# A change to a kernel

A Trainium2 kernel in raw Bass. Each change is traced through the code before it is run; then its result is given, and at the end why.

## The inputs

From the reference program:

~~~python
kernel_name = 'mk_dlrm_tower_d1_rec_r8_e823e0'
~~~

The reference program's inputs, by name, type and shape:

~~~text
r_dense_features: float32 [512, 128]
ids: int32 [512, 26]
tbl_0: float32 [12500, 128]
tbl_1: float32 [1250, 128]
tbl_2: float32 [125000, 128]
tbl_3: float32 [1000, 128]
tbl_4: float32 [12500, 128]
tbl_5: float32 [1250, 128]
tbl_6: float32 [1250, 128]
tbl_7: float32 [1000, 128]
tbl_8: float32 [12500, 128]
tbl_9: float32 [1000, 128]
tbl_10: float32 [1250, 128]
tbl_11: float32 [12500, 128]
tbl_12: float32 [1250, 128]
tbl_13: float32 [1250, 128]
tbl_14: float32 [1000, 128]
tbl_15: float32 [1000, 128]
tbl_16: float32 [1250, 128]
tbl_17: float32 [12500, 128]
tbl_18: float32 [1250, 128]
tbl_19: float32 [1250, 128]
tbl_20: float32 [12500, 128]
tbl_21: float32 [12500, 128]
tbl_22: float32 [1000, 128]
tbl_23: float32 [1000, 128]
tbl_24: float32 [1250, 128]
tbl_25: float32 [1250, 128]
W_top1: float32 [607, 512]
b_top1: float32 [512]
W_top2: float32 [512, 256]
b_top2: float32 [256]
W_top3: float32 [256, 1]
~~~

## The kernel

This version passes the check below.

~~~python
import concourse.bass as bass
from concourse import mybir
from concourse.alu_op_type import AluOpType as ALU
from contextlib import ExitStack
P = 128
BATCH, F, D = 512, 26, 128
H1, H2 = 512, 256
TILES = BATCH // P
TABLE_ROWS = [12500, 1250, 125000, 1000, 12500, 1250, 1250, 1000, 12500, 1000, 1250, 12500, 1250,
              1250, 1000, 1000, 1250, 12500, 1250, 1250, 12500, 12500, 1000, 1000, 1250, 1250]
ROWS = 1000
LOOKUPS = 6
ONEHOT = [f for f in range(F) if TABLE_ROWS[f] == ROWS][:LOOKUPS]
LATE_TILE = 2
GATHERED = [f for f in range(F) if f not in ONEHOT]
SLOT_FEATURE = [None] + ONEHOT + GATHERED
LATE_SLOT = len(ONEHOT)
SLOTS = len(SLOT_FEATURE)
WIDTH = 32
FIRST_GATHERED = 1 + len(ONEHOT)
FULL = ROWS // P
REST = ROWS - FULL * P
CHUNKS = FULL + 1
SPANS = [(slice(0, FULL), P), (FULL, REST)]
PARTS = 3
TABLE_SLOTS = 3
WARM_UP = 8
GROUP = 4
def groups_of(tile):
    slots = list(range(FIRST_GATHERED if tile >= LATE_TILE else LATE_SLOT, SLOTS))
    out, end = [], []
    if tile == TILES - 1:
        end = [[slots.pop()]]
    while slots:
        n = GROUP - (len(slots) % GROUP > 0)
        out.append(slots[:n])
        del slots[:n]
    return out + end
GROUPS = [groups_of(c) for c in range(TILES)]
def lookup_columns(t):
    return slice(LATE_TILE * P if 1 + t == LATE_SLOT else 0, BATCH)
QUAD = 4
QUADS = P // QUAD
UNIT = 4
UNITS = QUADS // UNIT
MOVING = SLOTS - 1
CUTS = [(0, 1, 1), (1, 3, 4), (4, 3, 7), (7, 3, 10), (10, 4, 14), (14, 4, 18), (18, 4, 22), (22, 4, 26)]
CUT_CELL = [sum(n * w for _, n, w in CUTS[:cut]) for cut in range(len(CUTS) + 1)]
CHUNKS_OF_PAIRS = CUT_CELL[-1] // P
HIGH_CUTS, LOW_CUTS = [7, 6, 5], [4, 3, 2, 1, 0]
HIGH = CUTS[HIGH_CUTS[-1]][0]
def pair_row_places():
    def source(i, j):
        a, b = SLOT_FEATURE[i], SLOT_FEATURE[j]
        if a is None:
            return D + b
        a, b = min(a, b), max(a, b)
        return D + F + a * (F - 1) - a * (a - 1) // 2 + (b - a - 1)
    return [(CUT_CELL[cut] + (jj - first) * width + i, source(i, jj + 1))
            for cut, (first, n, width) in enumerate(CUTS)
            for jj in range(first, first + n) for i in range(jj + 1)]
def schedule():
    last = len(ONEHOT) - 1
    group = [[("group", c, g) for g in range(len(GROUPS[c]))] for c in range(TILES)]
    dots = [[("dots", c, u) for u in range(UNITS)] for c in range(TILES)]
    prepare = [("prepare", t, 0) for t in range(len(ONEHOT))]
    onehot = [("onehot", t, 0) for t in range(len(ONEHOT))]
    out = [prepare[0], prepare[1]]
    early = list(group[0])
    for t in range(last):
        out.append(onehot[t])
        if t + 2 < last:
            out.append(prepare[t + 2])
        if t == 0:
            out.append(("dense", 0, 0))
        else:
            out += early[:1]
            del early[:1]
        if t == 3:
            out.append(("fold", 0, 0))
    out += early
    for c in range(TILES):
        pack, pairs, hidden1, hidden2, score = (
            [(step, c, 0)] for step in ("pack", "pairs", "hidden1", "hidden2", "score"))
        scored = [("score", c - 1, 0)] if c else []
        out += dots[c]
        if c == TILES - 1:
            out += [("hidden1_dense", c, 0)] + pack + scored + pairs + hidden1 + hidden2 + score
            break
        g = group[c + 1]
        late = [onehot[last]] if c == LATE_TILE - 1 else []
        if c == TILES - 2:
            out += pack + scored + g[0:1] + late + pairs + g[1:3] + hidden1 + g[3:4] + hidden2 + g[4:]
        elif c:
            out += pack + scored + g[0:3] + pairs + g[3:4]
            if c == LATE_TILE - 2:
                out.append(prepare[last])
            out += hidden1 + g[4:] + late + hidden2
        else:
            out += pack + g[0:4] + pairs + g[4:5]
            if c == LATE_TILE - 2:
                out.append(prepare[last])
            out += hidden1 + g[5:] + hidden2
    return out
SCHEDULE = schedule()
LAST_TILE = TILES - 1
FEATURE_ITEMS = [s for s in SCHEDULE if s[0] in ("onehot", "group")]
def is_early_lookup(item):
    return item[0] == "onehot" and lookup_columns(item[1]).start == 0
RING = 3
RING_ITEMS = [s for s in FEATURE_ITEMS if not is_early_lookup(s)]
EARLY_LOOKUPS = [s for s in FEATURE_ITEMS if is_early_lookup(s)]
def evacuator(item):
    kind, c, g = item
    if kind == "onehot" or c == 0 and kind == "group":
        return "scalar"
    return "vector" if g % 2 else "scalar"
def evacuations(items):
    return {who: sum(evacuator(x) == who for x in items) for who in ("vector", "scalar")}
def last_user(item):
    line = EARLY_LOOKUPS if item in EARLY_LOOKUPS else RING_ITEMS
    n = line.index(item) - RING
    if n < 0:
        return None
    who = evacuator(line[n])
    return who, evacuations(FEATURE_ITEMS[:FEATURE_ITEMS.index(line[n]) + 1])[who]
def before(item):
    return evacuations([x for x in SCHEDULE[:SCHEDULE.index(item)] if x in FEATURE_ITEMS])
def dlrm_tower(nc, ids_dram, dense_dram, onehot_ids_dram, tables, w1_dram, w2_dram, small_dram, out):
    F32, BF16, F16, I32 = mybir.dt.float32, mybir.dt.bfloat16, mybir.dt.float16, mybir.dt.int32
    ACT = mybir.ActivationFunctionType
    ctx = ExitStack()
    with ctx:
        def sb(name, shape, dt):
            return ctx.enter_context(nc.sbuf_tensor(name, shape, dt))
        def sem(name):
            return ctx.enter_context(nc.semaphore(name))
        nt = len(ONEHOT)
        ids = sb("ids", [P, TILES * F], I32)
        gathered = sb("gathered", [P, TILES, SLOTS - LATE_SLOT, D], F32)
        ident = sb("ident", [P, P], F32)
        row_id = sb("row_id", [P, CHUNKS], F32)
        id_words = sb("id_words", [P, 2, BATCH], I32)
        id_half = sb("id_half", [P, 2, BATCH], F16)
        table = sb("table", [P, TABLE_SLOTS, CHUNKS, D], F32)
        rest = sb("rest", [P, 2, CHUNKS, D], F32)
        low = sb("low", [P, 2, CHUNKS, D], BF16)
        hot = sb("hot", [P, 2, CHUNKS, BATCH], BF16)
        feat = sb("feat", [P, BATCH, WIDTH], F32)
        dense_t = sb("dense_t", [P, BATCH], F32)
        dots = sb("dots", [P, 2, MOVING, QUADS], F32)
        turned = sb("turned", [P, MOVING, WIDTH], F32)
        packed = sb("packed", [P, CHUNKS_OF_PAIRS * P], F32)
        pairs = sb("pairs", [P, 2, CHUNKS_OF_PAIRS, P], F32)
        h1 = sb("h1", [P, H1 // P, BATCH], F32)
        h2 = sb("h2", [P, H2 // P, BATCH], F32)
        w1 = sb("w1", [P, CHUNKS_OF_PAIRS + 2, H1], F32)
        w1_dense = sb("w1_dense", [P, H1], F32)
        w2 = sb("w2", [P, H1 // P, H2], F32)
        small = sb("small", [P, 8], F32)
        y = sb("y", [1, BATCH], F32)
        ring = [ctx.enter_context(nc.psum_tensor(f"ring{i}", [P, 512], F32)) for i in range(RING)]
        dot_banks = [ctx.enter_context(nc.psum_tensor(f"dots{i}", [P, 512], F32)) for i in range(RING)]
        bank_a = ctx.enter_context(nc.psum_tensor("bank_a", [P, 512], F32))
        bank_b = ctx.enter_context(nc.psum_tensor("bank_b", [P, 512], F32))
        ids_in, dense_in, small_in, w1_in, w2_in = (sem(n) for n in (
            "ids_in", "dense_in", "small_in", "w1_in", "w2_in"))
        ident_made, rows_made, ident_zero = sem("ident_made"), sem("rows_made"), sem("ident_zero")
        id_words_in = [sem(f"id_words_in{i}") for i in range(2)]
        id_half_made = sem("id_half_made")
        hot_made = sem("hot_made")
        table_in = [sem(f"table_in{i}") for i in range(TABLE_SLOTS)]
        rest_made, low_made = sem("rest_made"), sem("low_made")
        gather_in = [[sem(f"gather_in{c}_{g}") for g in range(len(GROUPS[c]))] for c in range(TILES)]
        ring_full, lookup_full = sem("ring_full"), sem("lookup_full")
        feat_put = {"vector": sem("feat_put_vector"), "scalar": sem("feat_put_scalar")}
        pads_zero, dense_put = sem("pads_zero"), sem("dense_put")
        dots_full = sem("dots_full")
        dots_put = {"vector": sem("dots_put_vector"), "scalar": sem("dots_put_scalar")}
        turned_made = sem("turned_made")
        packed_put = {"vector": sem("packed_put_vector"), "scalar": sem("packed_put_scalar")}
        w1_dense_made = sem("w1_dense_made")
        STAGES = ("pairs", "hidden1", "hidden2")
        a_full = {s: sem(f"{s}_a_full") for s in STAGES}
        b_full = {s: sem(f"{s}_b_full") for s in STAGES}
        a_put = {s: sem(f"{s}_a_put") for s in STAGES}
        b_put = {s: sem(f"{s}_b_put") for s in STAGES}
        score_full, score_put, stored = sem("score_full"), sem("score_put"), sem("stored")
        block = ctx.enter_context(nc.Block())
        @block.sync
        def _(sp):
            sp.dma_start(ids[:, :], ids_dram).then_inc(ids_in, 16)
            def load_ids(t):
                if t >= 2:
                    sp.wait_ge(id_half_made, t - 1)
                sp.dma_start(id_words[:, t % 2, :],
                             onehot_ids_dram[t:t + 1, :].broadcast_to([P, BATCH])).then_inc(id_words_in[t % 2], 16)
            def load_table(t):
                if t >= TABLE_SLOTS:
                    sp.wait_ge(rest_made, t - TABLE_SLOTS + 1)
                    sp.wait_ge(lookup_full, t - TABLE_SLOTS + 1)
                src = tables[ONEHOT[t]]
                sp.dma_start(table[:, t % TABLE_SLOTS, 0:FULL, :],
                             src[0:FULL * P, :].rearrange("(p n) d -> p n d", n=FULL)).then_inc(table_in[t % TABLE_SLOTS], 16)
                sp.dma_start(table[0:REST, t % TABLE_SLOTS, FULL, :], src[FULL * P:ROWS, :]).then_inc(table_in[t % TABLE_SLOTS], 16)
            load_ids(0)
            load_table(0)
            sp.dma_start(dense_t[:, :], dense_dram).then_inc(dense_in, 16)
            load_ids(1)
            load_table(1)
            load_ids(2)
            load_table(2)
            sp.dma_start(w1[:, :, :], w1_dram).then_inc(w1_in, 16)
            for t in range(3, nt):
                load_ids(t)
                load_table(t)
            sp.dma_start(small[:, :], small_dram).then_inc(small_in, 16)
            sp.dma_start(w2[:, :, :], w2_dram.rearrange("(k p) n -> p k n", p=P)).then_inc(w2_in, 16)
            sp.wait_ge(score_put, TILES)
            sp.dma_start(out, y[0:1, :]).then_inc(stored, 16)
            sp.wait_ge(stored, 16)
        @block.gpsimd
        def _(pool):
            nc.gpsimd.memset(ident[:, :], 0.0).then_inc(ident_zero, 1)
            pool.wait_ge(ident_zero, 1)
            nc.gpsimd.affine_select(out=ident[:, :], in_=ident[:, :], compare_op=ALU.not_equal, fill=1.0,
                                    base=0, pattern=[[-1, P]], channel_multiplier=1).then_inc(ident_made, 1)
            nc.gpsimd.iota(row_id[:, 0:FULL], pattern=[[1, FULL]], base=0, channel_multiplier=FULL,
                           allow_small_or_imprecise_dtypes=True).then_inc(rows_made, 1)
            nc.gpsimd.iota(row_id[:, FULL:CHUNKS], pattern=[[1, 1]], base=FULL * P, channel_multiplier=1,
                           allow_small_or_imprecise_dtypes=True).then_inc(rows_made, 1)
            pool.wait_ge(ids_in, 16)
            for c in range(TILES):
                for g, slots in enumerate(GROUPS[c]):
                    for s in slots:
                        f = SLOT_FEATURE[s]
                        nc.gpsimd.indirect_dma_start(
                            out=gathered[:, c, s - LATE_SLOT, :], out_offset=None, in_=tables[f],
                            in_offset=bass.IndirectOffsetOnAxis(ap=ids[:, c * F + f:c * F + f + 1], axis=0),
                        ).then_inc(gather_in[c][g], 16)
        def top_half(words):
            if len(words.shape) == 3:
                return words.bitcast(BF16).rearrange("p n (d half) -> p n d half", half=2)[:, :, :, 1]
            return words.bitcast(BF16).rearrange("p (d half) -> p d half", half=2)[:, :, 1]
        def feature_bank(item):
            if item in EARLY_LOOKUPS:
                n = EARLY_LOOKUPS.index(item)
                return dot_banks[n % RING], lookup_full, n + 1
            n = RING_ITEMS.index(item)
            return ring[n % RING], ring_full, n + 1
        def hidden_banks(c):
            return (bank_a, bank_b) if c < LAST_TILE else (ring[0], ring[1])
        def score_bank(c):
            return {LAST_TILE - 1: ring[2], LAST_TILE: ring[1]}.get(c, bank_b)
        def put_features(engine, copy, item):
            kind, c, g = item
            bank, full, count = feature_bank(item)
            engine.wait_ge(full, count)
            if kind == "onehot":
                cols = lookup_columns(c)
                last = copy(feat[:, cols, 1 + c].rearrange("p (c q k) -> p c k q", q=QUADS, k=QUAD),
                            bank[:, cols].rearrange("p (c k q) -> p c k q", k=QUAD, q=QUADS))
            else:
                s, w = GROUPS[c][g][0], len(GROUPS[c][g])
                last = copy(feat[:, c * P:(c + 1) * P, s:s + w].rearrange("p (q k) s -> p k q s", k=QUAD),
                            bank[:, 0:w * P].rearrange("p (s k q) -> p k q s", s=w, k=QUAD))
            last.then_inc(feat_put[evacuator(item)], 1)
        def put_dots(engine, copy, c, u, quarters, who):
            n = c * UNITS + u
            engine.wait_ge(dots_full, n + 1)
            if c >= 2 and u == 0:
                engine.wait_ge(turned_made, 2 * (c - 1))
            src = dot_banks[n % RING][:, :].rearrange("p (q m) -> p q m", q=UNIT)
            for k in quarters:
                part = slice(WIDTH * k, WIDTH * (k + 1))
                last = copy(dots[part, c % 2, 0:MOVING, UNIT * u:UNIT * (u + 1)],
                            src[part, :, k * MOVING:(k + 1) * MOVING].rearrange("p q m -> p m q"))
            last.then_inc(dots_put[who], 1)
        def pack(engine, copy, c, cuts, who):
            if c:
                engine.wait_ge(b_full["pairs"], c)
            for cut in cuts:
                first, n, width = CUTS[cut]
                cells = packed[:, CUT_CELL[cut]:CUT_CELL[cut + 1]].rearrange("p (j i) -> p j i", i=width)
                copy(cells, turned[:, first:first + n, 0:width]).then_inc(packed_put[who], 1)
        @block.scalar
        def _(act):
            def relu(dst, src, bias):
                return nc.scalar.activation(dst, src, ACT.Relu, bias=bias)
            for item in SCHEDULE:
                kind, c, g = item
                if kind == "prepare":
                    act.wait_ge(id_words_in[c % 2], 16 * (c // 2 + 1))
                    if c >= 2:
                        act.wait_ge(hot_made, CHUNKS * (c - 1))
                    nc.scalar.copy(id_half[:, c % 2, :], id_words[:, c % 2, :]).then_inc(id_half_made, 1)
                elif kind == "dense":
                    act.wait_ge(dense_in, 16)
                    nc.scalar.copy(feat[:, :, 0].rearrange("p (c q k) -> p c k q", q=QUADS, k=QUAD),
                                   dense_t[:, :].rearrange("p (c k q) -> p c k q", k=QUAD, q=QUADS)).then_inc(dense_put, 1)
                elif item in FEATURE_ITEMS and evacuator(item) == "scalar":
                    put_features(act, nc.scalar.copy, item)
                elif kind == "dots":
                    put_dots(act, nc.scalar.copy, c, g, (0, 1), "scalar")
                elif kind == "pack":
                    act.wait_ge(turned_made, 2 * c + 1)
                    pack(act, nc.scalar.copy, c, HIGH_CUTS, "scalar")
                elif kind == "pairs":
                    act.wait_ge(a_full["pairs"], c + 1)
                    nc.scalar.copy(pairs[:, c % 2, 2, :], bank_a[:, 0:P]).then_inc(a_put["pairs"], 1)
                elif kind == "hidden1":
                    act.wait_ge(a_full["hidden1"], c + 1)
                    act.wait_ge(small_in, 16)
                    for n in range(2):
                        last = relu(h1[:, n, c * P:(c + 1) * P], hidden_banks(c)[0][:, n * P:(n + 1) * P], small[:, n:n + 1])
                    last.then_inc(a_put["hidden1"], 1)
        @block.vector
        def _(dve):
            def relu(dst, src, bias):
                return nc.vector.tensor_scalar(dst, src, bias, 0.0, ALU.add, ALU.max)
            nc.vector.memset(feat[:, :, SLOTS:WIDTH], 0.0).then_inc(pads_zero, 1)
            for item in SCHEDULE:
                kind, c, g = item
                if kind == "prepare":
                    dve.wait_ge(id_half_made, c + 1)
                    if c == 0:
                        dve.wait_ge(rows_made, 2)
                    if c >= 2:
                        dve.wait_ge(lookup_full, c - 1)
                    cols = lookup_columns(c)
                    for n in range(CHUNKS):
                        k = P if n < FULL else REST
                        nc.vector.tensor_scalar(hot[0:k, c % 2, n, cols], id_half[0:k, c % 2, cols],
                                                row_id[0:k, n:n + 1], None, ALU.is_equal).then_inc(hot_made, 1)
                    dve.wait_ge(table_in[c % TABLE_SLOTS], 32 * (c // TABLE_SLOTS + 1))
                    for n, k in SPANS:
                        last = nc.vector.tensor_tensor(rest[0:k, c % 2, n, :], table[0:k, c % TABLE_SLOTS, n, :],
                                                       top_half(table[0:k, c % TABLE_SLOTS, n, :]), ALU.subtract)
                    last.then_inc(rest_made, 1)
                    dve.wait_ge(rest_made, c + 1)
                    for n, k in SPANS:
                        last = nc.vector.tensor_tensor(low[0:k, c % 2, n, :], rest[0:k, c % 2, n, :],
                                                       top_half(rest[0:k, c % 2, n, :]), ALU.subtract)
                    last.then_inc(low_made, 1)
                elif item in FEATURE_ITEMS and evacuator(item) == "vector":
                    put_features(dve, nc.vector.tensor_copy, item)
                elif kind == "dots":
                    put_dots(dve, nc.vector.tensor_copy, c, g, (2, 3), "vector")
                elif kind == "fold":
                    dve.wait_ge(w1_in, 16)
                    nc.vector.tensor_tensor(w1_dense[:, :], w1[:, CHUNKS_OF_PAIRS, :], w1[:, CHUNKS_OF_PAIRS + 1, :],
                                            ALU.add).then_inc(w1_dense_made, 1)
                elif kind == "pack":
                    dve.wait_ge(dots_put["scalar"], (c + 1) * UNITS)
                    dve.wait_ge(dots_put["vector"], (c + 1) * UNITS)
                    if c:
                        dve.wait_ge(packed_put["scalar"], c * len(HIGH_CUTS))
                        dve.wait_ge(packed_put["vector"], c * len(LOW_CUTS))
                    for part in (slice(HIGH, MOVING), slice(0, HIGH)):
                        nc.vector.transpose(turned[:, part, :], dots[:, c % 2, part, :]).then_inc(turned_made, 1)
                    dve.wait_ge(turned_made, 2 * c + 2)
                    pack(dve, nc.vector.tensor_copy, c, LOW_CUTS, "vector")
                elif kind == "pairs":
                    dve.wait_ge(b_full["pairs"], c + 1)
                    nc.vector.tensor_copy(pairs[:, c % 2, 0:2, :],
                                          bank_b[:, 0:2 * P].rearrange("p (n b) -> p n b", n=2)).then_inc(b_put["pairs"], 1)
                elif kind == "hidden1":
                    dve.wait_ge(b_full["hidden1"], c + 1)
                    dve.wait_ge(small_in, 16)
                    for n in range(2):
                        last = relu(h1[:, 2 + n, c * P:(c + 1) * P], hidden_banks(c)[1][:, n * P:(n + 1) * P],
                                    small[:, 2 + n:3 + n])
                    last.then_inc(b_put["hidden1"], 1)
                elif kind == "hidden2":
                    dve.wait_ge(a_full["hidden2"], c + 1)
                    for m in range(H2 // P):
                        last = relu(h2[:, m, c * P:(c + 1) * P], hidden_banks(c)[0][:, m * P:(m + 1) * P],
                                    small[:, 4 + m:5 + m])
                    last.then_inc(a_put["hidden2"], 1)
                elif kind == "score":
                    dve.wait_ge(score_full, c + 1)
                    nc.vector.tensor_copy(y[0:1, c * P:(c + 1) * P], score_bank(c)[0:1, 0:P]).then_inc(score_put, 1)
        @block.tensor
        def _(pe):
            def first_layer(c, n, dense_part, pairs_part):
                dst = hidden_banks(c)[n // 2][:, (n % 2) * P:(n % 2 + 1) * P]
                ns = slice(n * P, (n + 1) * P)
                if dense_part:
                    last = nc.tensor.matmul(dst, w1_dense[:, ns], dense_t[:, c * P:(c + 1) * P],
                                            start=pairs_part or n % 2 == 0, stop=False, skip_group_check=True)
                if pairs_part:
                    for chunk in range(CHUNKS_OF_PAIRS):
                        last = nc.tensor.matmul(dst, w1[:, chunk, ns], pairs[:, c % 2, chunk, :], start=False,
                                                stop=(chunk == CHUNKS_OF_PAIRS - 1), skip_group_check=True)
                return last
            pe.wait_ge(ident_made, 1)
            for _ in range(WARM_UP):
                nc.tensor.matmul(bank_a[:, 0:P], ident[:, :], ident[:, :], start=True, stop=True)
            for item in SCHEDULE:
                kind, c, g = item
                cols = slice(c * P, (c + 1) * P)
                if item in FEATURE_ITEMS:
                    bank, full, _ = feature_bank(item)
                    free = last_user(item)
                    if free:
                        pe.wait_ge(feat_put[free[0]], free[1])
                if kind == "onehot":
                    pe.wait_ge(table_in[c % TABLE_SLOTS], 32 * (c // TABLE_SLOTS + 1))
                    cols = lookup_columns(c)
                    for part in range(PARTS):
                        if part == 1:
                            pe.wait_ge(rest_made, c + 1)
                        if part == 2:
                            pe.wait_ge(low_made, c + 1)
                        for n in range(CHUNKS):
                            k = P if n < FULL else REST
                            if part == 0:
                                pe.wait_ge(hot_made, CHUNKS * c + n + 1)
                                weights = top_half(table[0:k, c % TABLE_SLOTS, n, :])
                            elif part == 1:
                                weights = top_half(rest[0:k, c % 2, n, :])
                            else:
                                weights = low[0:k, c % 2, n, :]
                            last = nc.tensor.matmul(bank[:, cols], weights, hot[0:k, c % 2, n, cols],
                                                    start=(part == 0 and n == 0),
                                                    stop=(part == PARTS - 1 and n == CHUNKS - 1))
                    last.then_inc(full, 1)
                elif kind == "group":
                    pe.wait_ge(gather_in[c][g], 16 * len(GROUPS[c][g]))
                    for n, s in enumerate(GROUPS[c][g]):
                        last = nc.tensor.transpose(bank[:, n * P:(n + 1) * P], gathered[:, c, s - LATE_SLOT, :],
                                                   ident[:, :])
                    last.then_inc(full, 1)
                elif kind == "dots":
                    n = c * UNITS + g
                    if g == 0:
                        for who, count in before(item).items():
                            if count:
                                pe.wait_ge(feat_put[who], count)
                        if c == 0:
                            pe.wait_ge(pads_zero, 1)
                            pe.wait_ge(dense_put, 1)
                    if n >= RING:
                        pe.wait_ge(dots_put["scalar"], n - RING + 1)
                        pe.wait_ge(dots_put["vector"], n - RING + 1)
                    for q in range(UNIT):
                        b = c * P + (g * UNIT + q) * QUAD
                        still = feat[:, b:b + QUAD, :].rearrange("p b s -> p (b s)")
                        last = nc.tensor.matmul(dot_banks[n % RING][:, q * P:q * P + QUAD * MOVING], still,
                                                feat[:, b:b + QUAD, 1:SLOTS], start=True, stop=True)
                    last.then_inc(dots_full, 1)
                elif kind == "pairs":
                    if c:
                        pe.wait_ge(a_put["hidden2"], c)
                    pe.wait_ge(packed_put["scalar"], len(HIGH_CUTS) * (c + 1))
                    nc.tensor.transpose(bank_a[:, 0:P], packed[:, 2 * P:3 * P], ident[:, :]).then_inc(a_full["pairs"], 1)
                    if c == LAST_TILE:
                        pe.wait_ge(b_put["hidden1"], c)
                    elif c:
                        pe.wait_ge(score_put, c)
                    nc.tensor.transpose(bank_b[:, P:2 * P], packed[:, P:2 * P], ident[:, :])
                    pe.wait_ge(packed_put["vector"], len(LOW_CUTS) * (c + 1))
                    nc.tensor.transpose(bank_b[:, 0:P], packed[:, 0:P], ident[:, :]).then_inc(b_full["pairs"], 1)
                elif kind == "hidden1_dense":
                    for n in range(H1 // P):
                        first_layer(c, n, True, False)
                elif kind == "hidden1":
                    if c == 0:
                        pe.wait_ge(w1_dense_made, 1)
                    pe.wait_ge(a_put["pairs"], c + 1)
                    pe.wait_ge(b_put["pairs"], c + 1)
                    for n in range(H1 // P):
                        last = first_layer(c, n, c < LAST_TILE, True)
                        if n == 1:
                            last.then_inc(a_full["hidden1"], 1)
                    last.then_inc(b_full["hidden1"], 1)
                elif kind == "hidden2":
                    if c == 0:
                        pe.wait_ge(w2_in, 16)
                    for half, put in enumerate((a_put, b_put)):
                        pe.wait_ge(put["hidden1"], c + 1)
                        for m in range(H2 // P):
                            for n in (2 * half, 2 * half + 1):
                                last = nc.tensor.matmul(hidden_banks(c)[0][:, m * P:(m + 1) * P],
                                                        w2[:, n, m * P:(m + 1) * P], h1[:, n, cols],
                                                        start=(m == 0 and n == 0), stop=(n == H1 // P - 1),
                                                        skip_group_check=True)
                    last.then_inc(a_full["hidden2"], 1)
                elif kind == "score":
                    pe.wait_ge(a_put["hidden2"], c + 1)
                    for m in range(H2 // P):
                        last = nc.tensor.matmul(score_bank(c)[0:1, 0:P], small[:, 6 + m:7 + m], h2[:, m, cols],
                                                start=(m == 0), stop=(m == H2 // P - 1))
                    last.then_inc(score_full, 1)
def kernel(**inputs):
    import numpy as np
    import concourse.bacc as bacc
    from concourse.bass_utils import run_bass_kernel_spmd as run
    x = {name: np.asarray(a) for name, a in inputs.items()}
    w1 = x["W_top1"]
    w1_tiles = np.zeros((P, CHUNKS_OF_PAIRS + 2, H1), w1.dtype)
    for cell, row in pair_row_places():
        w1_tiles[cell % P, cell // P] = w1[row]
    w1_tiles[:, CHUNKS_OF_PAIRS] = w1[0:D]
    w1_tiles[:, CHUNKS_OF_PAIRS + 1] = w1[w1.shape[0] - D:]
    small = np.concatenate([x["b_top1"].reshape(-1, P).T, x["b_top2"].reshape(-1, P).T,
                            x["W_top3"].reshape(-1, P).T], axis=1)
    arrays = {
        "ids": x["ids"].reshape(TILES, P, F).transpose(1, 0, 2).reshape(P, TILES * F),
        "dense": x["r_dense_features"].T,
        "onehot_ids": x["ids"].T[ONEHOT],
        "w1": w1_tiles, "w2": x["W_top2"], "small": small,
    }
    arrays.update({f"tbl_{f}": x[f"tbl_{f}"] for f in range(F)})
    arrays = {name: np.ascontiguousarray(a) for name, a in arrays.items()}
    nc = bacc.Bacc("TRN2", target_bir_lowering=False, num_devices=1)
    ap = {name: nc.dram_tensor("in_" + name, a.shape, mybir.dt.from_np(a.dtype), kind="ExternalInput").ap()
          for name, a in arrays.items()}
    out = nc.dram_tensor("scores", (BATCH, 1), mybir.dt.float32, kind="ExternalOutput").ap()
    dlrm_tower(nc, ap["ids"], ap["dense"], ap["onehot_ids"], [ap[f"tbl_{f}"] for f in range(F)],
               ap["w1"], ap["w2"], ap["small"], out.rearrange("b o -> o b"))
    result = run(nc, [{"in_" + name: a for name, a in arrays.items()}], core_ids=[0])
    return result.results[0]["scores"]
~~~

## The check

Each version is built for the chip and then run in the instruction-level simulator with its race detector on. The run must end, and the outputs must be finite and agree with the reference within bounds. A version can fail by a data race, a semaphore race, a deadlock, NaN or inf, wrong values, a read of memory that it has not written, or a refusal by the build. The simulator fills memory that was never written with NaN and refuses most reads of bytes that still belong to an earlier tile.

## Change 1, to the kernel above

~~~diff
--- before.py
+++ after.py
@@ -11,7 +11,7 @@
 ROWS = 1000
 LOOKUPS = 6
 ONEHOT = [f for f in range(F) if TABLE_ROWS[f] == ROWS][:LOOKUPS]
-LATE_TILE = 2
+LATE_TILE = 0
 GATHERED = [f for f in range(F) if f not in ONEHOT]
 SLOT_FEATURE = [None] + ONEHOT + GATHERED
 LATE_SLOT = len(ONEHOT)
~~~

### Trace

1. The diff has one hunk: `LATE_TILE = 2` becomes `0`. It feeds `groups_of`, `lookup_columns` and, through it, `is_early_lookup`, and the schedule tests `c == LATE_TILE - 1` and `c == LATE_TILE - 2`. Touched through these: gather groups and their `gather_in` semaphores, ring banks, lookups in `dot_banks`, and slot 6 of `feat`. No shape changes.

2. Constants. Tables of 1000 rows are features 3, 7, 9, 14, 15, 22, 23, so `ONEHOT` holds the first six. `LATE_SLOT` is 6, `FIRST_GATHERED` is 7, `SLOTS` is 27. Slot 6 therefore carries feature 22, lookup t = 5.

3. Groups. `range(FIRST_GATHERED if tile >= LATE_TILE else LATE_SLOT, SLOTS)` now gives slots 7..26 in every tile. Tiles 0 to 2 have 20 slots, five groups of 4. Tile 3 pops slot 26, leaving 19: one group of 3, four of 4, then the single slot, six groups. Formerly tiles 0 and 1 had 21 slots and gathered slot 6. No gather of slot 6 remains, so the lookup must supply it for all 512 columns.

4. Does the lookup do so? `lookup_columns(5)` is now `slice(0, 512)`, matching that intention. Its place in the schedule decides. The opening loop is `for t in range(last)` with last = 5: it emits `onehot` 0..4 and, through `t + 2 < last`, prepares 2..4 after the first two. The late items come from `late = [onehot[last]] if c == LATE_TILE - 1`, now c == -1, and `if c == LATE_TILE - 2: out.append(prepare[last])`, now c == -2. With c in 0..3 neither is ever true. Thus ("prepare", 5, 0) and ("onehot", 5, 0) are absent from `SCHEDULE`.

5. Does missing work stop any engine? SP still loads t = 5: `load_ids(5)` waits `id_half_made` >= 4, and prepares 0..4 raise it to 5. `load_table(5)` waits `rest_made` >= 3 and `lookup_full` >= 3; both reach 5. No wait on any engine asks for a sixth lookup, since the PE, ACT and DVE all walk the same schedule. The hang suspicion closes on those counts.

6. Are reused buffers safe? Table slot 2 is overwritten by t = 5 after lookup 2 signals `lookup_full` = 3, and `rest_made` = 3 covers the DVE's read for rest; the low pass reads `rest`, not `table`. `id_words[:, 1]` is overwritten after `id_half_made` = 4, which includes the copy for t = 3. Nothing to race there.

7. Ring counts. `RING_ITEMS` is 5 + 5 + 5 + 6 = 21 groups; `EARLY_LOOKUPS` is five lookups in `dot_banks`. `last_user` recomputes its counts from these lists. Items 18, 19, 20 sit in ring 0, 1, 2; before dots of tile 3 the PE waits for every `feat_put` count in `before(item)`, so `hidden1_dense` into ring 0 and 1 and score 2 into ring 2 follow the evacuations. The slices `g[0:4]`, `g[4:5]`, `g[5:]` cover five groups, and tile 3's slices cover six.

8. Who writes `feat[:, :, 6]`? The dense copy writes slot 0; lookups 0..4 write `1 + c`, slots 1..5; groups write 7..26; the memset writes `SLOTS:WIDTH`, 27..31. Slot 6 has no writer for any batch row.

9. Who reads it? For dots 0 of tile 0, `still = feat[:, b:b + QUAD, :]` includes slot 6 of rows 0..3, and the moving operand `feat[:, b:b + QUAD, 1:SLOTS]` includes it too. Every wait before that matmul is met: `feat_put`, `pads_zero` and `dense_put` do not cover slot 6. The operand contains the NaN fill in every partition. The product is NaN throughout stationary rows k*32 + 6 and moving columns for slot 6. These cells go through `dots`, `turned`, `packed` and `pairs`, and each `hidden1` sum takes them over all pair rows, so NaN spreads to every batch column.

10. Weighing. The unwritten slot is met on every schedule at the first dots matmul; no race, hang or build limit found precedes it. The fault is an unwritten SBUF read whose visible form under the NaN fill is a non-finite operand and product. That makes NaN the expected report, with a report of the unwritten read itself as the nearby alternative.

Verdict before the run: it produces NaN or inf (chance of passing: 2 in 100).

### Result

The version read memory that it had not written, or went out of bounds.

~~~text
RuntimeError: Attempt to read data for sbuf tensor feat (id: 16) accessed memory that's partially uninitialized
~~~

## Trying a fix

Steps 4, 8 and 9 found this fault: the message's `feat` is the tensor whose slot 6 has no writer once `onehot[5]` drops out of `SCHEDULE`. With `LATE_TILE = 0`, the opening loop must carry `prepare[5]` and `onehot[5]` before the dots of tile 0.

~~~diff
--- before.py
+++ after.py
@@ -61,5 +61,5 @@
             for jj in range(first, first + n) for i in range(jj + 1)]
 def schedule():
-    last = len(ONEHOT) - 1
+    last = len(ONEHOT) - (LATE_TILE > 0)
     group = [[("group", c, g) for g in range(len(GROUPS[c]))] for c in range(TILES)]
     dots = [[("dots", c, u) for u in range(UNITS)] for c in range(TILES)]
~~~

With `last` at 6, the loop emits lookups 0 to 5 and prepares 2 to 5 ahead of dots 0, whose `feat_put` wait rises to 11 scalar evacuations. Lookup 5 takes `dot_banks[2]` after lookup 2 is evacuated. Its preparation waits for `lookup_full` of 4, already issued earlier on the PE, so no cycle appears. `onehot[last]` and `prepare[last]` would be out of range, but their conditions never hold. The chief risk is an overlooked bank or count. Chance of passing: 94 in 100.

The patched version passed the check.

The pass confirms that the patch cures the fault: lookup 5 fills slot 6 for all 512 columns, and nothing of the change is given up. "the opening loop must carry" is too strong: any place behind lookup 4 and before the dots of tile 0 with the same waits would serve, for example after `out += early`. `LATE_TILE = 1` would still drop both late items, since the c = 0 branch emits no `late` and `c == LATE_TILE - 2` would be c == -1, which never holds (not run). The patched version was not run on a chip.

## Why change 1 failed

The deciding rule is the check's own: bytes must be written before they are read. It applies at the first dots matmul, whose `feat_put` waits count only the producers that `SCHEDULE` lists, so a missing lookup is not waited for.

Before the change, `LATE_TILE = 2` matched the two tests at c = 0 and c = 1, and tiles 0 and 1 gathered slot 6.

The result on a chip would be wrong too: the code never brings feature 22 into `feat`, so stale SBUF contents would enter the scores.

The trace in hindsight. The cause was right, but the predicted report was not. Steps 4 and 8 decided it and hold. Step 10 is false in "makes NaN the expected report": the simulator refuses the uninitialized read of `feat`, so the NaN product that step 9 follows through `dots`, `turned`, `packed` and `pairs` is never reached. Step 10 named the unwritten read only as "the nearby alternative". The recounted numbers hold: 20 slots in five groups for tiles 0 to 2, six groups in tile 3, 21 ring items. The refusal came too early to test the later ring and score banks of step 7. The patched version keeps those 21 ring items and the same groups, and its pass bears out the ring part of that step in the simulator; its early lookups are six, not five.

To carry over. When a constant sets the tile at which work is inserted through equality tests against a loop counter, evaluate those tests at the new value and list the writers of every slot that the first consumer reads.
